# Two-layer graph network: attention, then two-hop graph convolution, with normalisation

A Trainium2 kernel in Tile, and a series of changes to it. Each change is traced through the code, then its result is given.

The kernel walks 8 batch pairs of 8 node blocks; each step computes scores for the next block on TensorE, exponentials on ScalarE, and weighted sums into the `pacc` accumulator. Products with the adjacency matrix run between these as `Run` objects, one block of a Winograd scheme each, in the two one-bank PSUM tags `f0` and `f1`; inside the loop the small products `values`, `project` and `mix` borrow whichever tag `f_other` names. `transposed` turns a pair around through a DRAM tile `d`, and `x0T_in_order` regroups the columns of that result from tag `"oT"` into tag `"o"` before `mix` reads it. The code is written under `manual_schedule`; Tile's semaphores order readers and writers, and no-ops on `nc.sync` made by `passed` hold some matmuls behind earlier ones.

## The inputs

The reference program's inputs, by name, type and shape:

~~~text
x: float32 [16, 1024, 64]
adj: float32 [1024, 1024]
L0_gnn_Wq: float32 [64, 64]
L0_gnn_bq: float32 [64]
L0_gnn_Wk: float32 [64, 64]
L0_gnn_bk: float32 [64]
L0_gnn_Wv: float32 [64, 64]
L1_gnn_weight: float32 [320, 64]
L1_gnn_bias: float32 [64]
~~~

## The kernel

This version passes the check below.

~~~python
from contextlib import ExitStack
import concourse.bass as bass
import concourse.tile as tile
from concourse import mybir
from concourse.bass import ts
from concourse.masks import make_identity
from concourse._compat import with_exitstack
FP = mybir.dt.float32
AF = mybir.ActivationFunctionType
ALU = mybir.AluOpType
AX = mybir.AxisListType
@with_exitstack
def gnn_kernel(
    ctx: ExitStack,
    tc: tile.TileContext,
    x: bass.AP,
    adjT: bass.AP,
    wqT: bass.AP,
    bq: bass.AP,
    wkT: bass.AP,
    bk: bass.AP,
    wvT: bass.AP,
    w1: bass.AP,
    b1: bass.AP,
    out: bass.AP,
):
    nc = tc.nc
    N, B, C = out.shape
    P = 128
    K8 = N // P
    NP = B // 2
    HP = NP // 2
    H = 512
    G = 16
    EPS = 1e-5
    WARM = 7
    assert 2 * C == P and N == 2 * H and B * C == 2 * H and 2 * K8 == G and B == G
    const = ctx.enter_context(tc.tile_pool(name="const", bufs=1))
    big = ctx.enter_context(tc.tile_pool(name="big", bufs=1))
    small = ctx.enter_context(tc.tile_pool(name="small", bufs=4))
    att = ctx.enter_context(tc.tile_pool(name="att", bufs=2))
    psum = ExitStack()
    pf, pacc, psc = (
        to.enter_context(tc.tile_pool(name=name, bufs=bufs, space=bass.MemoryType.PSUM))
        for to, name, bufs in ((ctx, "pf", 1), (ctx, "pacc", 1), (psum, "psc", 2))
    )
    dram = ctx.enter_context(tc.tile_pool(name="dram", bufs=2, space=bass.MemoryType.DRAM))
    ctx.enter_context(tc.manual_schedule())
    half = [slice(j * C, (j + 1) * C) for j in range(2)]
    f_last = [1]
    def next_tag():
        f_last[0] = 1 - f_last[0]
        return f"f{f_last[0]}"
    def f_tile(name):
        return pf.tile([P, H], FP, tag=next_tag(), name=name)
    def f_other(name):
        return pf.tile([P, H], FP, tag=f"f{1 - f_last[0]}", name=name)
    def sc_tile(name):
        return psc.tile([P, N], FP, tag="sc", name=name)
    xs = big.tile([P, NP, K8, P], FP, tag="xs", name="xs")
    aT = big.tile([P, K8, N], FP, tag="aT", name="aT")
    g2 = const.tile([P, P], FP, tag="g2", name="g2")
    nc.vector.memset(g2, 0.0)
    early = att.tile([P, N], FP, tag="oT", name="early", bufs=1)
    wqk = early[0:C, 0:128].rearrange("p (s c) -> p s c", s=2)
    w1s = early[:, 256:576].rearrange("p (s c) -> p s c", s=5)
    wv2 = const.tile([P, P], FP, tag="wv2", name="wv2")
    nc.vector.memset(wv2, 0.0)
    bks = const.tile([C, 1], FP, tag="bks", name="bks")
    b1r = const.tile([1, C], FP, tag="b1r", name="b1r")
    a_in = adjT.rearrange("(k p) i -> p k i", p=P)
    x_in = x.rearrange("p q k b c -> p q k (b c)")
    def load_x(pairs, ks):
        nc.sync.dma_start(xs[:, pairs, ks], x_in[:, pairs, ks])
    def load_a(ks, r):
        nc.sync.dma_start(aT[:, ks, ts(r, H)], a_in[:, ks, ts(r, H)])
    first = slice(0, 2)
    load_x(first, slice(0, 1))
    load_a(slice(0, 1), 0)
    for k in range(1, K8):
        if k in (1, 2, 4):
            load_x(first, slice(k, 2 * k))
        load_a(slice(k, k + 1), 0)
        if k == 5:
            nc.sync.dma_start(wqk[:, 0], wqT)
            nc.sync.dma_start(wqk[:, 1], wkT)
    nc.sync.dma_start(bks, bk[:, None])
    nc.sync.dma_start(b1r, b1[None, :])
    load_x(slice(2, 4), slice(0, 8))
    for k in (4, 6, 0, 2):
        load_a(slice(k, k + 2), 1)
    for j in range(2):
        nc.sync.dma_start(wv2[half[j], half[j]], wvT)
        nc.sync.dma_start(w1s[half[j]], w1.rearrange("(s c) o -> c s o", c=C))
    for q in (4, 6):
        load_x(slice(q, q + 2), slice(0, 8))
    idle = f_tile("idle")
    for _ in range(WARM):
        nc.tensor.matmul(idle[:, 0:P], g2, g2, start=True, stop=True)
    ident = const.tile([P, P], FP, tag="ident", name="ident")
    make_identity(nc, ident)
    expo = const.tile([P, G], FP, tag="expo", name="expo")
    nc.vector.memset(expo, -0.5)
    ones = const.tile([1, P], FP, tag="ones", name="ones")
    nc.vector.memset(ones, 1.0)
    def centred(w):
        rows, n, _ = w.shape
        s = small.tile([P, n], FP, tag="cs", name="cs")
        nc.vector.tensor_reduce(s[0:rows], w, AX.X, ALU.add)
        nc.vector.scalar_tensor_tensor(
            w, s[0:rows, :, None].to_broadcast([rows, n, C]), -1.0 / C, w, op0=ALU.mult, op1=ALU.add
        )
    w3 = const.tile([P, 3, C], FP, tag="w3", name="w3")
    w24 = const.tile([P, C], FP, tag="w24", name="w24")
    def value_weights():
        for j in range(2):
            centred(wv2[half[j], None, half[j]])
    def mix_weights():
        nc.vector.tensor_add(w24, w1s[:, 2], w1s[:, 4])
        nc.vector.tensor_scalar(w3[:, 0], w24, 2.0, None, op0=ALU.mult)
        nc.vector.tensor_add(w3[:, 1], w1s[:, 1], w1s[:, 3])
        nc.vector.tensor_sub(w3[:, 2], w1s[:, 0], w24)
        for j in range(2):
            nc.vector.tensor_add(w3[half[j], 2], w3[half[j], 2], ident[half[j], half[j]])
        centred(w3)
    UY = big.tile([P, K8, 2 * H], FP, tag="uy", name="UY")
    XB = big.tile([P, K8, 2 * H], FP, tag="xb", name="XB")
    K4 = K8 // 2
    Q = H // 2
    S = big.tile([P, 3, K4, H], FP, tag="s", name="S")
    def a_block(r, c):
        return aT[:, K4 * c : K4 * (c + 1), H * r : H * (r + 1)]
    SIDE = {
        1: a_block(0, 0), 2: a_block(0, 1), 3: S[:, 2], 4: a_block(1, 1),
        5: S[:, 0], 6: S[:, 1], 7: a_block(1, 0),
    }
    def sums_of_adj(*which):
        for n in which:
            out, x, y, op = {
                3: (SIDE[7], SIDE[1], SIDE[7], ALU.subtract),
                2: (SIDE[6], SIDE[4], SIDE[7], ALU.subtract),
                1: (SIDE[5], SIDE[6], SIDE[1], ALU.add),
                4: (SIDE[3], SIDE[2], SIDE[6], ALU.subtract),
            }[n]
            nc.vector.tensor_tensor(out, x, y, op)
    def quarter(big_tile, h, r, c):
        t = big_tile[:, K4 * r : K4 * (r + 1), h * H + c * Q : h * H + (c + 1) * Q]
        return t.rearrange("p k (q f) -> p q k f", q=2)
    def x_quarter(h, r, c):
        q = HP * h + 2 * c
        return xs[:, q : q + 2, K4 * r : K4 * (r + 1)]
    def into(big_tile, h):
        def d(r, c, group):
            i = K4 * r + group[0]
            t = big_tile[:, i : i + len(group), h * H + c * Q : h * H + (c + 1) * Q]
            return t.rearrange("p g (q f) -> p g q f", q=2)
        return d
    def into_x(h):
        def d(r, c, group):
            q, i = HP * h + 2 * c, K4 * r + group[0]
            return xs[:, q : q + 2, i : i + len(group)].rearrange("p q g f -> p g q f")
        return d
    def place(t):
        return t.rearrange("p (k q f) -> p q k f", k=K4, q=2)
    FIRST = {
        1: "u=", 2: "00=", 4: "10=", 6: "10+p u+p", 7: "10+p 11=", 5: "11+p u+p", 3: "01=",
    }
    SECOND = {
        1: "u=", 2: "00=", 6: "u+p", 7: "10= 11=", 4: "10+p", 5: "11+p u+p", 3: "01=",
    }
    THIRD = {
        1: "u= 00+p", 2: "00+p", 5: "11+p 01+p", 3: "01+p", 6: "u+p 01+u 11+u",
        7: "10+p 11+p", 4: "10+p 10+u",
    }
    class Hop:
        def __init__(self, b, d, t, u, todo):
            self.b, self.d, self.u, self.todo = b, d, u, todo
            self.side = {1: b(0, 0), 2: b(1, 0), 3: b(1, 1), 4: t[3], 5: t[0], 6: t[1], 7: t[2]}
        def sums(self, *which):
            b, s = self.b, self.side
            for n in which:
                out, x, y = {
                    1: (s[5], b(0, 1), b(0, 0)), 2: (s[6], b(1, 1), s[5]),
                    3: (s[7], s[6], b(0, 0)), 4: (s[4], b(1, 0), s[6]),
                }[n]
                nc.vector.tensor_tensor(out, x, y, ALU.subtract)
        def unit(self, po, n, i, k, split, start):
            for t in range(2 if split else 1):
                w = C if split else P
                j = i * P + t * w
                nc.tensor.matmul(
                    po[t * w : (t + 1) * w], SIDE[n][:, k, j : j + w], self.side[n][:, :, k, :],
                    start=start, stop=True, skip_group_check=True,
                )
        def quadrants(self, po, n, i, t, ks):
            made = []
            for k in ks:
                made += [
                    nc.tensor.matmul(
                        po[half[c]], SIDE[n][half[t], k, i * P + c * C : i * P + (c + 1) * C],
                        self.side[n][half[t], :, k, :],
                        start=t == 0 and k == 0, stop=True, skip_group_check=True,
                    )
                    for c in range(2)
                ]
            return made
        def product(self, po, n, group, split, first=True):
            for g, i in enumerate(group):
                for k in range(K4):
                    self.unit(po[:, ts(g, Q)], n, i, k, split, first and g % 2 == 0 and k == 0)
        def evict(self, po, n, group, copy=nc.vector.tensor_copy):
            po = po[:, 0 : len(group) * Q].rearrange("p (g q f) -> p g q f", q=2, f=P)
            u = self.u[:, group[0] : group[-1] + 1].rearrange("p g (q f) -> p g q f", q=2)
            for op in self.todo[n].split():
                if op == "u=":
                    copy(u, po)
                elif op == "u+p":
                    nc.vector.tensor_tensor(u, po, u, ALU.add)
                else:
                    d = self.d(int(op[0]), int(op[1]), group)
                    x, y = {"=": (po, u), "+p": (po, d), "+u": (u, d)}[op[2:]]
                    nc.vector.tensor_tensor(d, x, y, ALU.add)
    A4 = P // 32
    XT, GT, ACC, PU, OT, SQ, RSTD, X0T, XM = ({} for _ in range(9))
    def by_block(t):
        return t.rearrange("c (k a n) -> c a k n", k=K8, a=A4)
    def by_place(t):
        return t.rearrange("c (a k n) -> c a k n", k=K8, a=A4)
    def rows(p):
        return xs[:, p].rearrange("p k (b c) -> p (k b) c", b=2)
    def xT(p):
        if p not in XT:
            XT[p] = att.tile([P, N], FP, tag="xT", name="xT")
        return XT[p]
    def first_xT(b):
        pt = f_tile("pt")
        for k in range(4):
            nc.tensor.transpose(pt[:, ts(k, P)], xs[:, 0, 4 * b + k], ident)
        return lambda: nc.scalar.activation(
            by_place(xT(0))[:, :, 4 * b : 4 * b + 4],
            pt.rearrange("c (k a n) -> c a k n", k=4, a=A4), AF.Copy,
        )
    def transposed(p, dst, queue=nc.gpsimd):
        t = att.tile([P, N], FP, tag="t", name="blocks", bufs=1)
        nc.vector.transpose(
            t.rearrange("p (b k n) -> p k b n", b=A4, k=K8),
            xs[:, p].rearrange("p k (b n) -> p k b n", b=A4),
        )
        d = dram.tile([P, N], FP, tag="d", name="d")
        queue.dma_start(d, t)
        for b in range(A4):
            queue.dma_start(
                dst[32 * b : 32 * b + 32].rearrange("c (a w) -> c a w", a=A4),
                d.rearrange("(a c) (b w) -> b c a w", a=A4, b=A4)[b],
            )
    def project(p, j, pq):
        if j == 0:
            GT[p] = att.tile([P, N], FP, tag="GT", name="GT")
        for b in range(2):
            nc.tensor.matmul(
                pq[half[b]], g2[half[j], half[j]], xT(p)[half[j], ts(b, H)], start=True, stop=True
            )
        def by_scalar():
            for b in range(2):
                put(nc.scalar, b)
        def by_vector():
            for b in range(2):
                put(nc.vector, b)
        def put(engine, b):
            g = by_block(GT[p])[half[j], 2 * b : 2 * b + 2]
            q = pq[half[b]].rearrange("c (a k n) -> c a k n", a=2, k=K8)
            if engine is nc.vector:
                nc.vector.tensor_scalar(g, q, gb[half[b]], None, op0=ALU.add)
            else:
                nc.scalar.activation(g, q, AF.Identity, bias=gb[half[b]])
        return (None, by_vector) if j == 0 else (by_scalar, None)
    def means(p):
        XM[p] = small.tile([P, G], FP, tag="xm", name="xm", bufs=NP)
        nc.vector.tensor_reduce(XM[p], rows(p), AX.X, ALU.add)
        nc.vector.tensor_scalar(XM[p], XM[p], 1.0 / C, None, op0=ALU.mult)
    def centre(p):
        nc.vector.tensor_tensor(
            rows(p), rows(p), XM[p][:, :, None].to_broadcast([P, G, C]), ALU.subtract
        )
    def scores(sc, p, m, j, h):
        for c in range(2):
            nc.tensor.matmul(
                sc[half[c], ts(h, H)], GT[p][half[j], m * P + c * C : m * P + (c + 1) * C],
                xT(p)[half[j], ts(h, H)], start=True, stop=True,
            )
    def exps(p, m, j, sc):
        if j == 0:
            PU[p, m] = ([], small.tile([P, 2], FP, tag="es", name="es"))
        es, sm = PU[p, m]
        nm = small.tile([P, 1], FP, tag="nm", name="nm")
        nc.vector.tensor_reduce(nm, sc, AX.X, ALU.max, negate=True)
        e = att.tile([P, N], FP, tag="e", name="e", bufs=4)
        nc.scalar.activation(e, sc, AF.Exp, bias=nm, accum_out=sm[:, j : j + 1])
        es.append(e)
    def scaled(p, m):
        es, sm = PU[p, m]
        ri = small.tile([P, 2], FP, tag="ri", name="ri")
        nc.vector.reciprocal(ri, sm)
        us = small.tile([P, 2, C], FP, tag="us", name="us")
        nc.vector.tensor_tensor(
            us, UY[:, m, ts(p, P)].rearrange("p (j c) -> p j c", j=2),
            ri[:, :, None].to_broadcast([P, 2, C]), ALU.mult,
        )
        PU[p, m] = (es, us)
    def weighted(p, m, t, h):
        if (m, t, h) == (0, 0, 0):
            ACC[p] = pacc.tile([P, N], FP, tag="acc", name="acc")
        es, us = PU[p, m]
        made = [
            nc.tensor.matmul(
                ACC[p][half[j], ts(h, H)], us[half[t], j], es[j][half[t], ts(h, H)],
                start=m == 0 and t == 0, stop=m == K8 - 1, skip_group_check=True,
            )
            for j in range(2)
        ]
        if h == 0 and (t or m):
            behind_mark(made, sum_mark.pop())
        if h == 1 and not (t and m == K8 - 1):
            sum_mark.append(passed(made))
    def attended(p):
        OT[p] = att.tile([P, N], FP, tag="oT", name="oT", bufs=1)
        nc.scalar.activation(by_block(OT[p]), by_place(ACC.pop(p)), AF.Copy)
    def values(p, j, po):
        for k in range(K8):
            for t in range(2):
                n = k * P + t * C
                nc.tensor.matmul(
                    po[half[t], ts(k, C)], OT[p][half[j], n : n + C], wv2[half[j], half[j]],
                    start=True, stop=True,
                )
        def add():
            r = xs[:, p, :, half[j]]
            nc.vector.tensor_add(r, po.rearrange("p (k c) -> p k c", c=C), r)
        return None, add
    def inv_std(sq, n):
        var = small.tile([P, n], FP, tag="var", name="var")
        rows_ = var.rearrange("p (s r) -> p s r", s=sq.shape[1]) if len(sq.shape) == 4 else var
        nc.vector.tensor_reduce(rows_, sq, AX.X, ALU.add)
        nc.vector.tensor_scalar(var, var, EPS, None, op0=ALU.add)
        rstd = small.tile([P, n], FP, tag="rstd", name="rstd", bufs=8)
        nc.gpsimd.tensor_tensor(rstd, var, expo[:, 0:n], ALU.pow)
        return rstd
    def squared(p):
        SQ[p] = att.tile([P, G, C], FP, tag="t", name="sq", bufs=1)
        nc.scalar.activation(SQ[p], rows(p), AF.Square, scale=C**-0.5)
    def spread(p):
        RSTD[p] = inv_std(SQ.pop(p), G)
    def normed(p):
        rstd = RSTD.pop(p)[:, :, None].to_broadcast([P, G, C])
        nc.vector.tensor_tensor(rows(p), rows(p), rstd, ALU.mult)
    def x0T(p):
        X0T[p] = att.tile([P, N], FP, tag="oT", name="x0T", bufs=1)
        transposed(p, X0T[p], nc.sync if p == NP - 1 else nc.gpsimd)
    def x0T_in_order(p):
        t = att.tile([P, N], FP, tag="o", name="x0T_k", bufs=1)
        nc.scalar.activation(by_block(t), by_place(X0T[p]), AF.Copy)
        X0T[p] = t
    def mix(p, kk, j, pm):
        pm = pm.rearrange("p (s k c) -> p s k c", s=4, k=2)
        for k in range(2):
            for c in range(2):
                n = (kk + k) * P + c * C
                nc.tensor.matmul(
                    pm[half[c], 0:3, k], X0T[p][half[j], n : n + C], w3[half[j]],
                    start=True, stop=True,
                )
        def part(dst):
            return dst[:, kk : kk + 2, p * P + j * C : p * P + (j + 1) * C]
        def by_scalar():
            nc.scalar.activation(part(UY), pm[:, 0], AF.Copy)
            nc.scalar.activation(part(XB), pm[:, 1], AF.Copy)
        def by_vector():
            nc.vector.tensor_tensor(
                xs[:, p, kk : kk + 2, half[j]], pm[:, 2],
                bias[:, None, :].to_broadcast([P, 2, C]), ALU.add,
            )
        return by_scalar, by_vector
    def both(what, *args, banks=None):
        banks = banks or [f_tile(f"both{j}") for j in range(2)]
        evict = [what(*args, j, banks[j]) for j in range(2)]
        return [do for turn in zip(*evict) for do in turn if do]
    u = att.tile([P, K4, Q], FP, tag="u", name="u", bufs=1)
    ONE = [(i,) for i in range(K4)]
    ALL = tuple(range(K4))
    t = [quarter(XB, 0, r, c) for r, c in ((0, 1), (0, 0), (1, 0), (1, 1))]
    hop_0 = Hop(lambda r, c: x_quarter(0, r, c), into(UY, 0), t, u, FIRST)
    t = [quarter(XB, 1, r, c) for r in range(2) for c in range(2)]
    hop_1 = Hop(lambda r, c: x_quarter(1, r, c), into(UY, 1), t, u, SECOND)
    def stream(n, places):
        for k in range(K4):
            for i in range(K4):
                hop_0.unit(places[i], n, i, k, False, k == 0 and i % 2 == 0)
    pu = [sc_tile(f"pu{n}") for n in range(2)]
    stream(1, [pu[0][:, ts(i, Q)] for i in range(K4)])
    hop_0.evict(pu[0], 1, ALL, nc.scalar.copy)
    pw = f_tile("pw")
    for j in range(2):
        nc.tensor.transpose(pw[0:C, ts(j, C)], wqk[:, j], ident[0:C, 0:C])
    wqk_o = early[0:C, 576:704].rearrange("p (s c) -> p s c", s=2)
    nc.vector.tensor_copy(wqk_o, pw[0:C, 0:P].rearrange("p (s c) -> p s c", c=C))
    wqk_d = early[0:C, 704:960].rearrange("p (s c) -> p s c", s=2)
    for j in range(2):
        nc.vector.tensor_copy(wqk_d[:, :, half[j]], wqk_o)
    centred(b1r[:, None, :])
    stream(2, [pu[1][:, ts(i, Q)] for i in range(K4)])
    hop_0.sums(1, 2, 4, 3)
    for b in range(2):
        first_xT(b)()
    pg = f_tile("pg")
    nc.tensor.matmul(pg[:, 0:C], wqk_d[:, 1], wqk_o[:, 0], start=True, stop=True)
    nc.tensor.matmul(pg[:, C : C + 1], wqk_d[:, 0], bks, start=True, stop=True)
    nc.tensor.matmul(pg[:, P : P + C], ones, b1r, start=True, stop=True)
    for j in range(2):
        nc.vector.tensor_copy(g2[half[j], half[j]], pg[half[j], 0:C])
    gb = const.tile([P, 1], FP, tag="gb", name="gb")
    nc.vector.tensor_copy(gb, pg[:, C : C + 1])
    bias = const.tile([P, C], FP, tag="bias", name="bias")
    nc.vector.tensor_copy(bias, pg[:, P : P + C])
    hop_0.evict(pu[1], 2, ALL)
    sums_of_adj(3)
    pv = pacc.tile([P, N], FP, tag="acc", name="pv")
    hop_0.product(pv, 4, (0, 1), False)
    for do in both(project, 0):
        do()
    sums_of_adj(2)
    hop_0.product(pv[:, H:], 4, (2, 3), False)
    hop_0.evict(pv, 4, ALL)
    sc = [sc_tile(f"sc{j}") for j in range(2)]
    for h in range(2):
        for j in range(2):
            scores(sc[j], 0, 0, j, h)
    for j in range(2):
        exps(0, 0, j, sc[j])
    y = [[quarter(UY, 0, r, c) for c in range(2)] for r in range(2)]
    hop_z = Hop(lambda r, c: y[r][c], into(XB, 0), (y[0][1], y[1][1], y[0][0], y[1][0]), u, THIRD)
    runs = []
    for hop, orders in (
        (hop_0, (((6, 7), ONE), ((5, 3), ONE))),
        (hop_1, (((1, 2), ONE), ((6, 7, 4), ONE), ((5, 3), ONE))),
        (hop_z, (((1, 2), ONE), ((3,), ONE), ((5,), ONE), ((6, 7, 4), ONE))),
    ):
        runs += [(hop, n, g) for order, groups in orders for g in groups for n in order]
    two_runs = {(0, 1), (0, 2), (1, 0), (HP, 5), (HP + 1, 5), (HP + 1, 6)}
    first_gap, second_gap = {}, {}
    def at(gap, step, do, *args):
        gap.setdefault(step, []).append(lambda: do(*args))
    at(second_gap, (0, 0), lambda: transposed(1, xT(1)))
    at(first_gap, (0, 1), sums_of_adj, 1)
    at(first_gap, (0, 2), sums_of_adj, 4)
    at(second_gap, (0, 3), value_weights)
    at(second_gap, (0, 5), mix_weights)
    for step, n in ((1, 0), 1), ((1, 1), 2), ((1, 6), 4), ((2, 1), 3):
        at(second_gap, step, hop_1.sums, n)
    for step, n in ((HP + 1, 1), 1), ((HP + 2, 0), 2), ((HP + 2, 1), 3), ((HP + 2, 5), 4):
        at(second_gap, step, hop_z.sums, n)
    for p in range(NP):
        at(second_gap, (p, 5 if p != HP + 2 else 6), means, p)
        if p in (HP + 1, NP - 1):
            at(second_gap, (p, 6), centre, p)
        else:
            at(first_gap, (p + 1, 0), centre, p)
        if p + 1 < NP:
            at(second_gap, (p + 1, 2), spread, p)
            at(second_gap, (p + 1, 3), normed, p)
            at(first_gap, (p + 1, 4), x0T, p)
        if p + 2 < NP:
            at(second_gap, (p, 7), lambda p: transposed(p, xT(p)), p + 2)
    small_of = {(p, 1): (values, p - 1) for p in range(1, NP)}
    small_of.update({(p, 4): (project, p + 1) for p in range(NP - 1)})
    for p in range(NP - 2):
        for i, step in enumerate(((p + 1, 7), (p + 2, 0), (p + 2, 2), (p + 2, 3))):
            small_of[step] = (mix, p, 2 * i)
    SYNC = mybir.DependencyInfo(mybir.DependencyClass.Sync, mybir.DependencyReason.DATA)
    sum_mark = []
    def passed(made):
        mark = nc.sync.nop(nofuse=True)
        for i in made:
            tc.add_manual_dep(mark.ins, i.ins.name, SYNC)
        return mark
    def behind_mark(made, mark):
        for i in made:
            tc.add_manual_dep(i.ins, mark.ins.name, SYNC)
    class Run:
        def __init__(self):
            self.hop, self.n, self.group = runs.pop(0)
            self.po = f_tile(f"p{self.n}")
        def part(self, t, i):
            made = self.hop.quadrants(self.po[:, 0:Q], self.n, self.group[0], t, (2 * i, 2 * i + 1))
            if t == 0 and i == 1:
                self.mark = passed(made[-2:])
            if t == 1 and i == 0:
                behind_mark(made[:2], self.mark)
        def evict(self):
            self.hop.evict(self.po[:, 0:Q], self.n, self.group)
    def whole_run():
        hop, n, group = runs.pop(0)
        po = f_tile(f"p{n}")
        hop.product(po, n, group, True)
        return lambda: hop.evict(po, n, group)
    late = [whole_run() for _ in range(2)]
    tail, before = None, None
    for p in range(NP):
        q = p - 1
        for m in range(K8):
            if (p, m) == (NP - 1, K8 - 1):
                break
            nxt = (p, m + 1) if m + 1 < K8 else (p + 1, 0)
            sc = sc_tile("sc0")
            scores(sc, *nxt, 0, 0)
            if tail:
                tail.part(1, 1)
                tail.evict()
            scores(sc, *nxt, 0, 1)
            if before:
                weighted(*before, 1, 0)
            scaled(p, m)
            for evict in late:
                evict()
            late = []
            if m == 2 and p:
                squared(q)
            todo = [Run() for _ in range(2 if (p, m) in two_runs else 1)]
            todo[0].part(0, 0)
            if before:
                weighted(*before, 1, 1)
                if m == 0:
                    attended(q)
                PU.pop(before)
            what = small_of.get((p, m))
            evict = (None, None)
            if what:
                evict = what[0](*what[1:], 0, f_other("small0"))
            sc1 = sc_tile("sc1")
            scores(sc1, *nxt, 1, 0)
            if evict[0]:
                evict[0]()
            exps(*nxt, 0, sc)
            if m == 6 and p:
                x0T_in_order(q)
            if evict[1]:
                evict[1]()
            for do in first_gap.get((p, m), ()):
                do()
            todo[0].part(0, 1)
            scores(sc1, *nxt, 1, 1)
            if what:
                evict = what[0](*what[1:], 1, f_other("small1"))
                if evict[0]:
                    evict[0]()
            exps(*nxt, 1, sc1)
            if what and evict[1]:
                evict[1]()
            for i in range(2):
                if len(todo) > 1:
                    todo[1].part(0, i)
                    if i:
                        todo[0].part(1, 0)
            weighted(p, m, 0, 0)
            if len(todo) > 1:
                todo[0].part(1, 1)
                todo[0].evict()
            weighted(p, m, 0, 1)
            todo[-1].part(1, 0)
            for do in second_gap.get((p, m), ()):
                do()
            tail, before = todo[-1], (p, m)
    tail.part(1, 1)
    tail.evict()
    scaled(NP - 1, K8 - 1)
    for h in range(2):
        weighted(*before, 1, h)
    evict = whole_run()
    es, us = PU.pop((NP - 1, K8 - 1))
    for h in range(2):
        for j in range(2):
            made = nc.tensor.matmul(
                ACC[NP - 1][half[j], ts(h, H)], us[:, j], es[j][:, ts(h, H)],
                start=False, stop=True, skip_group_check=True,
            )
            if sum_mark:
                behind_mark([made], sum_mark.pop())
    attended(NP - 1)
    evict()
    assert not runs
    STEPS = (1, 2, 7, 5, 6, 4, 3)
    CHAIN = {6: 1, 3: 5, 4: 7}
    TO = {1: ("00",), 2: ("00",), 5: ("11",), 6: ("01", "10", "11"), 7: ("11",), 3: ("01",), 4: ("10",)}
    FRESH = {(1, "00"), (7, "11"), (6, "01"), (6, "10")}
    q = NP - 1
    for_pool, for_vector = [], []
    def behind(pool=2, vector=1):
        for _ in range(min(vector, len(for_vector))):
            for_vector.pop(0)()
        for _ in range(min(pool, len(for_pool))):
            for_pool.pop(0)()
    def product(po, a, b, start):
        for g in range(2):
            for k in range(a.shape[1]):
                nc.tensor.matmul(
                    po[:, ts(g, b.shape[1] * P)], a[:, k, ts(g, P)], b[:, :, k, :],
                    start=start and g == 0 and k == 0, stop=True, skip_group_check=True,
                )
    def step(po, n, a, b, d, fresh=False, to=TO):
        product(po, a, b, n not in CHAIN)
        n_q = b.shape[1]
        src = po[:, 0 : 2 * n_q * P].rearrange("p (g q f) -> p g q f", q=n_q, f=P)
        for to in to[n]:
            dst = d(int(to[0]), int(to[1]))
            if fresh and (n, to) in FRESH:
                nc.scalar.copy(dst, src)
            else:
                nc.vector.tensor_tensor(dst, src, dst, ALU.add)
    y1 = [[quarter(UY, 1, r, c) for c in range(2)] for r in range(2)]
    t = [quarter(UY, 0, r, c) for r in range(2) for c in range(2)]
    hop_z = Hop(lambda r, c: y1[r][c], None, t, None, None)
    d_z = into(XB, 1)
    held = {}
    TO_Z = {**TO, 5: ("11", "01"), 7: ("11", "10")}
    def z_step(n, g, **kw):
        step(
            held[CHAIN.get(n, n), g], n, SIDE[n][:, :, ts(g, 2 * P)], hop_z.side[n],
            lambda r, c: d_z(r, c, (2 * g, 2 * g + 1)), to=TO_Z,
        )
        behind(**kw)
    def z_block(r, c):
        return XB[:, K4 * r : K4 * (r + 1), ts(c, H)]
    T_F = [UY[:, K4 * r : K4 * (r + 1), ts(c, H)] for r in range(2) for c in range(2)]
    B_F = {
        1: z_block(0, 0), 2: z_block(1, 0), 3: z_block(1, 1),
        5: T_F[0], 6: T_F[1], 7: T_F[2], 4: T_F[3],
    }
    def sum_of_z(n, k):
        x, y = {
            1: (z_block(0, 1), z_block(0, 0)), 2: (z_block(1, 1), T_F[0]),
            3: (T_F[1], z_block(0, 0)), 4: (z_block(1, 0), T_F[1]),
        }[n]
        x, y, o = (t[:, 2 * k : 2 * k + 2] for t in (x, y, T_F[n - 1]))
        nc.vector.tensor_tensor(o, x, y, ALU.subtract)
    def tiles(*tags):
        return [
            att.tile([P, N], FP, tag=tag, name=f"in_{tag}", bufs={"e": 4, "xT": 2, "GT": 2}.get(tag, 1))
            for tag in tags
        ]
    def blocks_of(t, n):
        return [
            t_[:, ts(j, 2 * n)].rearrange("p (k f) -> p k f", k=2)
            for t_ in t for j in range(N // (2 * n))
        ]
    class Inner:
        def __init__(self, n, b, sa, tb):
            a = {(r, c): SIDE[n][:, 2 * c : 2 * c + 2, ts(r, Q)] for r in range(2) for c in range(2)}
            b = {(r, c): b(r, c) for r in range(2) for c in range(2)}
            self.a = {1: a[0, 0], 2: a[0, 1], 3: sa[3], 4: a[1, 1], 5: sa[0], 6: sa[1], 7: sa[2]}
            self.b = {1: b[0, 0], 2: b[1, 0], 3: b[1, 1], 4: tb[3], 5: tb[0], 6: tb[1], 7: tb[2]}
            sub, add = ALU.subtract, ALU.add
            self.of_a = (
                (sa[2], a[0, 0], a[1, 0], sub), (sa[1], a[1, 1], sa[2], sub),
                (sa[0], sa[1], a[0, 0], add), (sa[3], a[0, 1], sa[1], sub),
            )
            self.of_b = (
                (tb[0], b[0, 1], b[0, 0], sub), (tb[1], b[1, 1], tb[0], sub),
                (tb[2], tb[1], b[0, 0], sub), (tb[3], b[1, 0], tb[1], sub),
            )
        @staticmethod
        def sums(which, engine=nc.gpsimd):
            return [lambda x=x: engine.tensor_tensor(*x) for x in which]
        def step(self, n, four_banks, d, fresh=False):
            i = {1: 0, 2: 1, 7: 2, 5: 3}[CHAIN.get(n, n)]
            b = self.b[n].rearrange("p k (q f) -> p q k f", f=P)
            step(four_banks[i], n, self.a[n], b, d, fresh)
    def of_full(n, tags):
        t = tiles(*tags)
        return Inner(
            n, lambda r, c: B_F[n][:, 2 * r : 2 * r + 2, ts(c, Q)],
            blocks_of(t[:2], Q), blocks_of(t[2:], Q),
        )
    def of_z(n, sa, tb):
        return Inner(n, lambda r, c: hop_z.side[n][:, c, 2 * r : 2 * r + 2], sa, tb)
    def in_z(r, c):
        def d(r_, c_):
            k, f = K4 * r + 2 * r_, H + Q * c + P * c_
            return XB[:, k : k + 2, f : f + P].rearrange("p g (q f) -> p g q f", q=1)
        return d
    def own(c):
        t = [att.tile([P, 2, K4, P], FP, tag="e", name=f"own{c}", bufs=4) for c in range(2)]
        return t, lambda r, c: t[c][:, :, 2 * r : 2 * r + 2].rearrange("p q g f -> p g q f")
    def in_x(r, c):
        def d(r_, c_):
            p, k = HP * c + 2 * c_, K4 * r + 2 * r_
            return xs[:, p : p + 2, k : k + 2].rearrange("p q g f -> p g q f")
        return d
    def added(t, r, c):
        def do(j):
            p = HP * c + 2 * j
            nc.gpsimd.dma_start(xs[:, p : p + 2, K4 * r : K4 * (r + 1)], t[j], accum_op=ALU.add)
        return [lambda j=j: do(j) for j in range(2)]
    count = [0]
    class Norm:
        def __init__(self, k, nk, p, n, fast=True):
            self.k, self.nk, self.p, self.n, self.fast = k, nk, p, n, fast
        def square(self):
            i = count[0] % K4
            count[0] += self.nk
            sq = a_block(0, 1)[:, i : i + self.nk, 0 : self.n * P]
            nc.scalar.activation(
                sq.rearrange("p s (q f) -> p q s f", f=P),
                xs[:, self.p : self.p + self.n, self.k : self.k + self.nk], AF.Square, scale=C**-0.5,
            )
            self.sq = sq.rearrange("p s (r c) -> p s r c", c=C)
        def variance(self):
            self.rstd = inv_std(self.sq, self.nk * 2 * self.n)
        def out(self):
            p, n = self.p, self.n
            for i in range(self.nk):
                k, rstd = self.k + i, self.rstd[:, 2 * n * i : 2 * n * (i + 1)]
                rows_ = xs[:, p : p + n, k].rearrange("p q (b c) -> p q b c", b=2)
                if self.fast:
                    rstd = rstd.rearrange("p (q b) -> p q b", b=2)
                    nc.vector.tensor_tensor(
                        rows_, rows_, rstd[:, :, :, None].to_broadcast([P, n, 2, C]), ALU.mult
                    )
                else:
                    for j in range(2 * n):
                        row = rows_[:, j // 2, j % 2]
                        nc.scalar.mul(row, row, rstd[:, j : j + 1])
                nc.sync.dma_start(
                    out[ts(k, P), 2 * p : 2 * (p + n)].rearrange("p (q b) c -> p q (b c)", b=2),
                    xs[:, p : p + n, k],
                )
    W = SIDE[1].rearrange("p k (q f) -> p k q f", f=P)
    def d_w(r, c):
        return W[:, 2 * r : 2 * r + 2, 2 * c : 2 * c + 2]
    def add_w(c, i):
        x_ = xs[:, HP * c : HP * (c + 1), K4 + i : K4 + i + 2]
        w_ = W[:, i : i + 2].rearrange("p k q f -> p q k f")
        nc.vector.tensor_tensor(x_, w_, x_, ALU.add)
    psum.close()
    pw = ctx.enter_context(tc.tile_pool(name="pw", bufs=4, space=bass.MemoryType.PSUM))
    w = [pw.tile([P, H], FP, tag="w", name=f"w{i}") for i in range(4)]
    wide = pacc.tile([P, N], FP, tag="acc", name="wide")
    held.update({
        (1, 0): wide[:, 0:H], (1, 1): wide[:, H:], (2, 0): w[0], (2, 1): w[3],
        (5, 0): w[1], (5, 1): w[0], (7, 0): w[3], (7, 1): w[2],
    })
    X, Y = ("xT", "xT", "GT", "GT"), ("o", "t", "oT", "u")
    one = of_full(1, X)
    (a3, a2, a1, a4), of_b = one.of_a, one.of_b
    for_vector += one.sums((a3, *of_b[:3], a2, a1, of_b[3], a4), nc.vector)
    for evict in both(mix, q - 1, 0) + both(mix, q - 1, 2, banks=w[1:3]):
        evict()
    z_step(2, 0, vector=2)
    for evict in both(values, q, banks=w[1:3]):
        evict()
    squared(q)
    z_step(1, 0, vector=2)
    for evict in both(mix, q - 1, K8 - 4):
        evict()
    spread(q)
    z_step(2, 1, vector=2)
    for evict in both(mix, q - 1, K8 - 2):
        evict()
    normed(q)
    x0T(q)
    for do in for_vector:
        do()
    for_vector.clear()
    U, d_u = own(0)
    for i, n in enumerate(STEPS):
        one.step(n, w, d_u, True)
        behind()
        if i == 4:
            x0T_in_order(q)
    for kk, banks in (0, None), (2, (w[1], w[0])):
        for evict in both(mix, q, kk, banks=banks):
            evict()
    hop_z.sums(1)
    V, d_v = own(1)
    t = [v.rearrange("p q k f -> p (q k f)") for v in V]
    z3 = of_z(
        3, blocks_of(t, Q),
        [SIDE[1][:, k, 0:Q].rearrange("p (k f) -> p k f", k=2) for k in range(K4)],
    )
    t = tiles(*X[:3])
    z4 = of_z(4, blocks_of(t[:2], Q), blocks_of(t[2:], P))
    for do in added(U, 0, 0) + z3.sums(z3.of_a) + z4.sums(z4.of_a):
        do()
    z_step(1, 1)
    for evict in both(mix, q, K8 - 4):
        evict()
    z_step(5, 0)
    for evict in both(mix, q, K8 - 2):
        evict()
    hop_z.sums(2)
    z_step(5, 1)
    hop_z.sums(3, 4)
    two = of_full(2, Y)
    for do in (
        z3.sums(z3.of_b) + z4.sums(z4.of_b) + two.sums(two.of_a) + two.sums(two.of_b)
    ):
        do()
    for g in range(2):
        for n in (6, 7):
            z_step(n, g)
    turn = [f_tile(f"w{i}") for i in (4, 5)] + [w[i] for i in (1, 0, 3, 2)]
    def next_banks(n):
        b = turn[:n]
        turn[:] = turn[n:] + b
        return b
    for z_n, d in (z3, in_z(0, 1)), (z4, in_z(1, 0)):
        b4 = next_banks(4)
        for n in STEPS:
            z_n.step(n, b4, d)
    five = of_full(5, X)
    sums_z = [[lambda n=n, k=k: sum_of_z(n, k) for k in range(2)] for n in range(1, 5)]
    for_vector += sums_z[0]
    b4 = next_banks(4)
    for i, n in enumerate(STEPS):
        two.step(n, b4, in_x(0, 0))
        behind()
        if i == 1:
            (a3, a2, a1, a4), of_b = five.of_a, five.of_b
            for do in five.sums((a3, *of_b[:3], a2, a1, of_b[3], a4)):
                do()
    six = of_full(6, Y)
    for_pool += six.sums(six.of_a)
    for_vector += sums_z[1] + six.sums(six.of_b, nc.vector)
    b4 = next_banks(4)
    norm = Norm(0, 2, 0, HP, False)
    for i, n in enumerate(STEPS):
        five.step(n, b4, d_v, True)
        behind()
        if i in (0, 2, 4):
            (norm.square, norm.variance, norm.out)[i // 2]()
    seven = of_full(7, X)
    for_pool += seven.sums(seven.of_a)
    for_vector += sums_z[2] + seven.sums(seven.of_b, nc.vector)
    b4 = next_banks(4)
    for n in STEPS:
        six.step(n, b4, d_u)
        behind()
    for_vector += [lambda t=t: nc.vector.tensor_tensor(V[t], V[t], U[t], ALU.add) for t in range(2)]
    for_vector += sums_z[3]
    b4 = next_banks(4)
    norm = Norm(2, 2, 0, HP, False)
    for i, n in enumerate(STEPS):
        seven.step(n, b4, d_w, True)
        if i == 1:
            for_pool += added(V, 1, 1) + added(V, 0, 1)
        behind(4)
        if i in (0, 2, 4):
            (norm.square, norm.variance, norm.out)[i // 2]()
    def wide_step(n, r, c, i, cols):
        po = next_banks(1)[0][:, 0 : cols.stop - cols.start]
        for k in range(K4):
            nc.tensor.matmul(
                po, SIDE[n][:, k, ts(i, P)], B_F[n][:, k, cols], start=k == 0, stop=k == K4 - 1
            )
        p = HP * c + cols.start // P
        x_ = xs[:, p : p + (cols.stop - cols.start) // P, K4 * r + i]
        nc.vector.tensor_tensor(x_, po.rearrange("p (q f) -> p q f", f=P), x_, ALU.add)
        return K4 * r + i, p, (cols.stop - cols.start) // P
    add_w(1, 0)
    late = [Norm(k, 2, HP, HP, fast) for k, fast in ((4, False), (6, False), (0, True), (2, True))]
    late[0].square()
    add_w(1, 2)
    late[1].square()
    for do in added(U, 1, 0):
        do()
    for i in range(K4):
        wide_step(3, 0, 1, i, slice(0, H))
        if i < 3:
            late[i].variance()
        if i == 1:
            late[2].square()
        elif i == 2:
            late[0].out()
            add_w(0, 0)
        elif i == 3:
            late[3].square()
            add_w(0, 2)
            late[3].variance()
            late[1].out()
    norms = []
    for step_, (i, cols) in enumerate((
        (0, slice(0, H)), (1, slice(0, H)), (2, slice(0, Q)), (2, slice(Q, H)),
        (3, slice(0, Q)), (3, slice(Q, Q + P)), (3, slice(Q + P, H)),
    )):
        k, p, n = wide_step(4, 1, 0, i, cols)
        norms.append(Norm(k, 1, p, n))
        norms[-1].square()
        if step_ < 5:
            (late[2], late[3], *norms)[step_].out()
            norms[-1].variance()
    for norm in norms[5:]:
        norm.variance()
    for norm in norms[3:]:
        norm.out()
_OUTS = [((1024, 16, 64), "float32")]
def kernel(**inputs):
    import numpy as _np
    import concourse.bacc as _bacc
    import concourse.tile as _tile
    from concourse import mybir as _mybir
    from concourse.bass_utils import run_bass_kernel_spmd as _run
    a = {name: _np.asarray(v) for name, v in inputs.items()}
    b, n, c = a["x"].shape
    laid = {
        "x": a["x"].reshape(b // 2, 2, n // 128, 128, c).transpose(3, 0, 2, 1, 4),
        "adjT": a["adj"].T,
        "wqT": a["L0_gnn_Wq"].T,
        "bq": a["L0_gnn_bq"],
        "wkT": a["L0_gnn_Wk"].T,
        "bk": a["L0_gnn_bk"],
        "wvT": a["L0_gnn_Wv"].T,
        "w1": a["L1_gnn_weight"],
        "b1": a["L1_gnn_bias"],
    }
    nc = _bacc.Bacc("TRN2", target_bir_lowering=False, num_devices=1)
    arrays, args = {}, []
    for name, v in laid.items():
        v = _np.ascontiguousarray(v)
        arrays[f"in_{name}_dram"] = v
        args.append(nc.dram_tensor(f"in_{name}_dram", v.shape, _mybir.dt.from_np(v.dtype), kind="ExternalInput").ap())
    for i, (shape, dtype) in enumerate(_OUTS):
        dt = _mybir.dt.from_np(_np.dtype(dtype))
        args.append(nc.dram_tensor(f"out_{i}_dram", shape, dt, kind="ExternalOutput").ap())
    with _tile.TileContext(nc) as tc:
        gnn_kernel(tc, *args)
    r = _run(nc, [arrays], core_ids=[0])
    got = tuple(r.results[0][f"out_{i}_dram"] for i in range(len(_OUTS)))
    return _np.ascontiguousarray(got[0].transpose(1, 0, 2))
~~~

## The check

Each version is built for the chip and then run in the instruction-level simulator with its race detector on. The run must end, and the outputs must be finite and agree with the reference within bounds. A version can fail by a data race (a PSUM bank conflict among them), a semaphore race, a deadlock, NaN or inf, wrong values, a read of memory that it has not written, or a refusal by the build. The simulator fills memory that was never written with NaN and refuses most reads of bytes that still belong to an earlier tile. Tile gives a tile its slot at its first write; tiles of one tag take their slots in the order in which the code first writes them, while other ready work may be reordered; a deadlock over slots is found when the kernel is built.

## Change 1, to the kernel above

~~~diff
--- before.py
+++ after.py
@@ -247,9 +247,9 @@
             xs[:, p].rearrange("p k (b n) -> p k b n", b=A4),
         )
         d = dram.tile([P, N], FP, tag="d", name="d")
-        queue.dma_start(d, t)
+        nc.sync.dma_start(d, t)
         for b in range(A4):
-            queue.dma_start(
+            nc.sync.dma_start(
                 dst[32 * b : 32 * b + 32].rearrange("c (a w) -> c a w", a=A4),
                 d.rearrange("(a c) (b w) -> b c a w", a=A4, b=A4)[b],
             )
@@ -524,6 +524,8 @@
             late = []
             if m == 2 and p:
                 squared(q)
+            if m == 6 and p:
+                x0T_in_order(q)
             todo = [Run() for _ in range(2 if (p, m) in two_runs else 1)]
             todo[0].part(0, 0)
             if before:
~~~

The change issues every DMA in `transposed` from `nc.sync` and adds a call of `x0T_in_order(q)` before the `Run` objects are made at `m == 6`, keeping the call after `exps`. Two things are to be checked: whether each `x0T_in_order` call reads `X0T[q]` in the layout and slot that its new tag-`"o"` tile requires, and whether the `nc.sync` DMAs and `passed` marks can all proceed in queue order.

`x0T_in_order` makes `t = att.tile([P, N], FP, tag="o", name="x0T_k", bufs=1)`, runs one activation from `by_place(X0T[p])` to `by_block(t)`, and ends with `X0T[p] = t`. At `p = 1`, `m = 6` the new call, before the `Run` objects, reads the tag-`"oT"` tile that step (1, 4) filled, and takes the only tag-`"o"` slot.

After `exps`, the kept call finds `X0T[0]` already naming that tag-`"o"` tile. Its activation must write a second tag-`"o"` tile, so it waits for the first to be released. The first is released only after its last reader, and that reader is this same activation. Two tiles must be live on one slot, and the circle closes in one instruction. The column order would be wrong too: 32-column block 1 belongs at 4, and a second regrouping puts it at 16. That needs a run, while the slot is settled at build.

On `nc.sync`, each DMA waits on an earlier-written `nc.vector.transpose` and on earlier-written readers of the slots it fills, and each mark on earlier-written matmuls, so the queue adds no circle.

Verdict: it deadlocks.

Result: the version deadlocked.

~~~text
DeadlockException: Deadlock detected!
Tile x0T_k_1224 (needed by I-1225, InstActivation from kernel.py::361) is waiting for a slot of tag 'o' of pool 'att' (bufs=1); all of that tag's slots are held by x0T_k_1206.
If the tiles on a line above must be live at the same time, raise bufs= for their tag or give some of them another tag.
  line 934, in kernel: with _tile.TileContext(nc) as tc:
~~~

## Change 2, to the kernel above

~~~diff
--- before.py
+++ after.py
@@ -240,16 +240,16 @@
             by_place(xT(0))[:, :, 4 * b : 4 * b + 4],
             pt.rearrange("c (k a n) -> c a k n", k=4, a=A4), AF.Copy,
         )
-    def transposed(p, dst, queue=nc.gpsimd):
+    def transposed(p, dst):
         t = att.tile([P, N], FP, tag="t", name="blocks", bufs=1)
         nc.vector.transpose(
             t.rearrange("p (b k n) -> p k b n", b=A4, k=K8),
             xs[:, p].rearrange("p k (b n) -> p k b n", b=A4),
         )
         d = dram.tile([P, N], FP, tag="d", name="d")
-        queue.dma_start(d, t)
+        nc.sync.dma_start(d, t)
         for b in range(A4):
-            queue.dma_start(
+            nc.sync.dma_start(
                 dst[32 * b : 32 * b + 32].rearrange("c (a w) -> c a w", a=A4),
                 d.rearrange("(a c) (b w) -> b c a w", a=A4, b=A4)[b],
             )
@@ -355,7 +355,7 @@
         nc.vector.tensor_tensor(rows(p), rows(p), rstd, ALU.mult)
     def x0T(p):
         X0T[p] = att.tile([P, N], FP, tag="oT", name="x0T", bufs=1)
-        transposed(p, X0T[p], nc.sync if p == NP - 1 else nc.gpsimd)
+        transposed(p, X0T[p])
     def x0T_in_order(p):
         t = att.tile([P, N], FP, tag="o", name="x0T_k", bufs=1)
         nc.scalar.activation(by_block(t), by_place(X0T[p]), AF.Copy)
@@ -524,6 +524,8 @@
             late = []
             if m == 2 and p:
                 squared(q)
+            if m == 6 and p:
+                x0T_in_order(q)
             todo = [Run() for _ in range(2 if (p, m) in two_runs else 1)]
             todo[0].part(0, 0)
             if before:
@@ -540,8 +542,6 @@
             if evict[0]:
                 evict[0]()
             exps(*nxt, 0, sc)
-            if m == 6 and p:
-                x0T_in_order(q)
             if evict[1]:
                 evict[1]()
             for do in first_gap.get((p, m), ()):
@@ -560,6 +560,11 @@
                     todo[1].part(0, i)
                     if i:
                         todo[0].part(1, 0)
+            if what:
+                evict = what[0](*what[1:], 1, f_other("small1"))
+                for do in evict:
+                    if do:
+                        do()
             weighted(p, m, 0, 0)
             if len(todo) > 1:
                 todo[0].part(1, 1)
~~~

The change moves the DMAs of `transposed` to `nc.sync`, calls `x0T_in_order(q)` earlier in the step, and adds a `small1` block before `weighted(p, m, 0, 0)`, keeping the existing one. Two things are to be checked: whether the DMAs into `X0T[q]` precede the moved `x0T_in_order(q)`, and whether `values` adds each half's product into `xs` exactly once per pair.

`x0T` is entered by `at(first_gap, (p + 1, 4), x0T, p)`, so pair `q`'s four DMAs, 32 rows each, are written at step 4 and the moved `x0T_in_order(q)` at step 6. Tile tracks the tile between them, so the activation waits for all four. The earlier tag-`"o"` tile had its last `mix` at step 3. This place holds.

`small_of` has `(values, p - 1)` at step (p, 1) for `p` from 1 to 7. The `small0` call covers `j = 0` once. The kept `small1` block calls `values` with `j = 1`, and the added block calls it with `j = 1` again. Neither `OT[q]` nor `wv2` changes between them, so both `small1` tiles hold the same product.

`add` is `nc.vector.tensor_add(r, po.rearrange("p (k c) -> p k c", c=C), r)`, a read and write of `xs[:, p, :, half[j]]`. Pairs 0 to 6 therefore get twice the attention term in their second batch, and the normalisation that `squared` begins at step 2 takes in that sum. Repeating `project` or `mix` only overwrites equal data. Batches 1, 3, up to 13 come out wrong.

Verdict: it gives wrong values.

Result: the version gave wrong values.

~~~text
output 0 (16, 1024, 64): relative error 4.875e-02 (under 2e-2 is asked for); farthest at (9, 656, 56): 0.18297366797924042 for 0.724505603313446
~~~

## Change 3, to the kernel above

~~~diff
--- before.py
+++ after.py
@@ -240,16 +240,16 @@
             by_place(xT(0))[:, :, 4 * b : 4 * b + 4],
             pt.rearrange("c (k a n) -> c a k n", k=4, a=A4), AF.Copy,
         )
-    def transposed(p, dst, queue=nc.gpsimd):
+    def transposed(p, dst):
         t = att.tile([P, N], FP, tag="t", name="blocks", bufs=1)
         nc.vector.transpose(
             t.rearrange("p (b k n) -> p k b n", b=A4, k=K8),
             xs[:, p].rearrange("p k (b n) -> p k b n", b=A4),
         )
         d = dram.tile([P, N], FP, tag="d", name="d")
-        queue.dma_start(d, t)
+        nc.sync.dma_start(d, t)
         for b in range(A4):
-            queue.dma_start(
+            nc.sync.dma_start(
                 dst[32 * b : 32 * b + 32].rearrange("c (a w) -> c a w", a=A4),
                 d.rearrange("(a c) (b w) -> b c a w", a=A4, b=A4)[b],
             )
@@ -355,7 +355,7 @@
         nc.vector.tensor_tensor(rows(p), rows(p), rstd, ALU.mult)
     def x0T(p):
         X0T[p] = att.tile([P, N], FP, tag="oT", name="x0T", bufs=1)
-        transposed(p, X0T[p], nc.sync if p == NP - 1 else nc.gpsimd)
+        transposed(p, X0T[p])
     def x0T_in_order(p):
         t = att.tile([P, N], FP, tag="o", name="x0T_k", bufs=1)
         nc.scalar.activation(by_block(t), by_place(X0T[p]), AF.Copy)
@@ -524,6 +524,8 @@
             late = []
             if m == 2 and p:
                 squared(q)
+            if m == 6 and p:
+                x0T_in_order(q)
             todo = [Run() for _ in range(2 if (p, m) in two_runs else 1)]
             todo[0].part(0, 0)
             if before:
@@ -540,26 +542,23 @@
             if evict[0]:
                 evict[0]()
             exps(*nxt, 0, sc)
-            if m == 6 and p:
-                x0T_in_order(q)
             if evict[1]:
                 evict[1]()
             for do in first_gap.get((p, m), ()):
                 do()
             todo[0].part(0, 1)
             scores(sc1, *nxt, 1, 1)
-            if what:
-                evict = what[0](*what[1:], 1, f_other("small1"))
-                if evict[0]:
-                    evict[0]()
             exps(*nxt, 1, sc1)
-            if what and evict[1]:
-                evict[1]()
             for i in range(2):
                 if len(todo) > 1:
                     todo[1].part(0, i)
                     if i:
                         todo[0].part(1, 0)
+            if what:
+                evict = what[0](*what[1:], 1, f_other("small1"))
+                for do in evict:
+                    if do:
+                        do()
             weighted(p, m, 0, 0)
             if len(todo) > 1:
                 todo[0].part(1, 1)
~~~

The change moves the DMAs of `transposed` to `nc.sync`, calls `x0T_in_order(q)` before the `Run` objects are made, and moves the `small1` block to just before `weighted(p, m, 0, 0)`. Two things are to be checked: whether the `small1` bank is free when written and evicted before its tag's next tile, and whether `X0T[q]` is complete and tag `"o"` free at the earlier `x0T_in_order(q)`.

`two_runs` holds (0, 1), (0, 2), (1, 0), (4, 5), (5, 5) and (5, 6); `small_of` has none of these. A step with a small product therefore has one `Run` on one of `f0`, `f1`, and `f_other` names the other tag for `small0` and `small1`. That tag's earlier holder is `tail`, whose `tail.evict()` is written before the `Run` is made. Both evictions of `small0` are written before `todo[0].part(0, 1)`; `small1` is first written later, and `for do in evict:` empties it at once. The tag's next tile is the next step's `Run`. Every last reader is written before the next first write.

`x0T(q)` is written at step (p, 4): four DMAs on `nc.sync`, 32 of 128 rows each, which Tile makes the activation at step 6 wait for. Tag `"o"` is empty at `p = 1`; afterwards its holder's last reader is `mix` with `kk = 6` at step (p, 3), whose `small1` half also lies in step 3. The call runs once per `q`, and `mix` first reads the result at step 7, or after the loop for pair 6. On `nc.sync`, each DMA waits on its earlier-written transpose and on earlier-written readers of the slots it fills, and each `passed` mark on earlier-written matmuls, so that queue adds no circle.

Verdict: it passes the check.

Result: the version passed the check.

## Change 4, to the kernel above

~~~diff
--- before.py
+++ after.py
@@ -247,9 +247,9 @@
             xs[:, p].rearrange("p k (b n) -> p k b n", b=A4),
         )
         d = dram.tile([P, N], FP, tag="d", name="d")
-        queue.dma_start(d, t)
+        nc.sync.dma_start(d, t)
         for b in range(A4):
-            queue.dma_start(
+            nc.sync.dma_start(
                 dst[32 * b : 32 * b + 32].rearrange("c (a w) -> c a w", a=A4),
                 d.rearrange("(a c) (b w) -> b c a w", a=A4, b=A4)[b],
             )
@@ -283,11 +283,13 @@
             rows(p), rows(p), XM[p][:, :, None].to_broadcast([P, G, C]), ALU.subtract
         )
     def scores(sc, p, m, j, h):
-        for c in range(2):
+        return [
             nc.tensor.matmul(
                 sc[half[c], ts(h, H)], GT[p][half[j], m * P + c * C : m * P + (c + 1) * C],
                 xT(p)[half[j], ts(h, H)], start=True, stop=True,
             )
+            for c in range(2)
+        ]
     def exps(p, m, j, sc):
         if j == 0:
             PU[p, m] = ([], small.tile([P, 2], FP, tag="es", name="es"))
~~~

The change issues every DMA in `transposed` from `nc.sync`, leaving the `queue` parameter unused, and makes `scores` return its two matmuls as a list. Two things are to be checked: whether the DMAs through `d` stay ordered and cannot block the `passed` marks on `nc.sync` for good, and whether `scores` still issues both matmuls with the same operands and order.

In `transposed`, one DMA fills `d` and four DMAs read it. The Trainium skill's DMA page says that one queue does not order a dependent DMA, so the completion wait matters: `d` is a Tile tile, and Tile puts that wait before the four. Tile would let a `d` tile be rewritten only after its four reads.

A DMA on `nc.sync` waits for its `nc.vector.transpose` and for the slot of its destination. The `"oT"` slot at step 4 was last read by `values` at step 1; the `"xT"` slot refilled at step 7 was last read by `scores` at step 6. A `passed` mark waits for matmuls in `made`, issued before it; `behind_mark` holds matmuls behind a mark made earlier, and `sum_mark` holds at most one. Every wait points to an earlier line, so the queue drains in written order.

`scores` builds its list with `c` going 0, 1, with unchanged operands `sc[half[c], ts(h, H)]`, `GT[p]` and `xT(p)`. Each caller discards the list, so the same two matmuls issue in the same order.

Verdict: it passes the check.

Result: the version passed the check.

## Change 5, on top of change 3

~~~diff
--- before.py
+++ after.py
@@ -542,6 +542,8 @@
             if evict[0]:
                 evict[0]()
             exps(*nxt, 0, sc)
+            if m == 6 and p:
+                x0T_in_order(q)
             if evict[1]:
                 evict[1]()
             for do in first_gap.get((p, m), ()):
~~~

The change adds a call of `x0T_in_order(q)` after `exps(*nxt, 0, sc)` at `m == 6`, beside the call already made before the `Run` objects. Two things are to be checked: whether the tag-`"o"` slot, with `bufs=1`, is free for each `x0T_k` tile at its first write, and whether `X0T[q]` holds the order `mix` expects after all the calls.

Tag `"o"` has `bufs=1`, and `x0T_in_order` writes a fresh `x0T_k` tile with one activation whose source is `by_place(X0T[p])`, then sets `X0T[p] = t`. The version it starts from calls this once per `q` at `m == 6`. At `p = 1` that call reads the tag-`"oT"` tile, takes the empty tag-`"o"` slot and leaves `X0T[0]` naming the new tile.

The added call, after `exps(*nxt, 0, sc)`, reads that tile and must write another of the same tag. Its write waits for the slot; the slot is freed after the holder's last read; that last read is the activation that is waiting. No `mix` stands between the two calls, since the next is at step 7. One slot against two tiles in one instruction can never proceed.

For the order, `mix` indexes `n = (kk + k) * P + c * C`, blocks grouped by `k`. One call gives that from (a k n); a second would send 32-column block 1 to 16 instead of 4. This fault shows only in values, whereas slots are settled when the kernel is built.

Verdict: it deadlocks.

Result: the version deadlocked.

~~~text
DeadlockException: Deadlock detected!
Tile x0T_k_1224 (needed by I-1225, InstActivation from kernel.py::361) is waiting for a slot of tag 'o' of pool 'att' (bufs=1); all of that tag's slots are held by x0T_k_1206.
If the tiles on a line above must be live at the same time, raise bufs= for their tag or give some of them another tag.
  line 933, in kernel: with _tile.TileContext(nc) as tc:
~~~

## Change 6, on top of change 3

~~~diff
--- before.py
+++ after.py
@@ -524,8 +524,6 @@
             late = []
             if m == 2 and p:
                 squared(q)
-            if m == 6 and p:
-                x0T_in_order(q)
             todo = [Run() for _ in range(2 if (p, m) in two_runs else 1)]
             todo[0].part(0, 0)
             if before:
~~~

The change removes the `x0T_in_order(q)` call at `m == 6` from the main loop, leaving the one call among the later `one.step` iterations. Two things are to be checked: whether `mix` reads `X0T[p]` in the column order it indexes for every pair, and whether the tag-`"oT"` slot of `x0T` is released before `attended` writes the next `oT` tile.

`transposed` leaves columns as (a k n), while `mix` indexes `n = (kk + k) * P + c * C`, which is (k a n). Without the loop call, pairs 0 to 6 keep the first order, so `mix` would take the wrong nodes. That shows only in a run; the slots are met first, at build.

Tag `"oT"` has one slot, taken by pair 0's `x0T` at step (1, 4). Its readers are now `mix` at steps (1, 7), (2, 0), (2, 2) and (2, 3). At step (2, 0), `attended(1)` is written before that step's `mix`, and its activation needs a new `"oT"` tile, so it waits.

`manual_schedule` keeps ScalarE's instructions in written order, so `by_scalar`, written later and copying two parts of `small0` into `UY` and `XB`, stands behind `attended`. `small0` keeps the single bank of the tag `f_other` names, and the matmuls of `small1` wait for it. Those matmuls read `x0T`, so `x0T` keeps its slot: `attended` waits on `x0T`, `x0T` on `small1`, `small1` on `small0`, and `small0` on `attended`.

Verdict: it deadlocks.

Result: the version deadlocked.

~~~text
DeadlockException: Deadlock detected!
Tile oT_1343 (needed by I-1344, InstActivation from kernel.py::327) is waiting for a slot of tag 'oT' (without tag= or offset=, a tile's tag is its name) of pool 'att' (bufs=1); all of that tag's slots are held by x0T_1101.
Tile small1_1373 (needed by I-1374, InstMatmult from kernel.py::368) is waiting for a slot of tag 'f1' of pool 'pf' (bufs=1); all of that tag's slots are held by small0_1345.
If the tiles on a line above must be live at the same time, raise bufs= for their tag or give some of them another tag.
  line 929, in kernel: with _tile.TileContext(nc) as tc:
~~~
